# A change to a kernel

A Trainium2 kernel in raw Bass for eight cores. Each change is traced through the code before it is run; then its result is given, and at the end why.

## The inputs

The reference program's inputs, by name, type and shape, before any split over the cores:

~~~text
x: float32 [8, 224, 512]
ctx_1024: float32 [8, 750, 512]
L0_attn_Wq: float32 [512, 512]
L0_attn_Wkv_short: float32 [512, 1024]
L0_attn_Wkv_long: float32 [512, 1024]
L0_attn_Wo: float32 [512, 512]
L0_attn_mix_weight: float32 []
L0_attn_decay_factor: float32 []
L0_xattn_Wq: float32 [512, 512]
L0_xattn_Wkv: float32 [1024, 512]
L0_xattn_Wo: float32 [512, 512]
L0_ffn_router_w: float32 [512, 4]
L0_ffn_router_b: float32 [4]
L0_ffn_wq: float32 [4, 512, 512]
L0_ffn_bq: float32 [4, 512]
L0_ffn_wk: float32 [4, 512, 512]
L0_ffn_bk: float32 [4, 512]
L0_ffn_wv: float32 [4, 512, 512]
L0_ffn_bv: float32 [4, 512]
L0_ffn_wo: float32 [4, 512, 512]
L0_ffn_bo: float32 [4, 512]
~~~

## The kernel

This version passes the check below. Parts that the changes do not touch are left out, as marked.

~~~python
from contextlib import ExitStack
import concourse.bass as bass
from concourse import mybir
ALU = mybir.AluOpType
ACT = mybir.ActivationFunctionType
AX = mybir.AxisListType
F32 = mybir.dt.float32
F32R = mybir.dt.float32r
CORES, L, D, H, E, C = 8, 224, 512, 16, 4, 750
HD = D // H
T = L // 2
QT = L // T
KC = D // 128
M = KC
R = 128 // HD
# ... lines 16 to 23 left out
NPV = 2
SPLIT_ROWS = 3 * HD
DMA = 16
class BankRing:
# ... lines 28 to 30 left out
        self.ready = new_sem(f"{name}_bank_ready")
        self.free = [new_sem(f"{name}_bank_free{i}") for i in range(NA)]
    def bank(self, job):
        return self.tiles[self.at[job] % NA]
    def freed(self, job):
        return self.free[self.at[job] % NA]
def take_bank(pe, ring, job):
    if ring.at[job] >= NA:
        pe.wait_ge(ring.freed(job), ring.at[job] // NA)
def wait_done(eng, ring, job):
    eng.wait_ge(ring.ready, ring.at[job] + 1)
def wait_read(eng, ring, job):
    eng.wait_ge(ring.freed(job), ring.at[job] // NA + 1)
class Chain:
    def __init__(self, eng, sem):
        self.eng, self.sem, self.k = eng, sem, 0
    def link(self, ins):
        self.k += 1
        ins.then_inc(self.sem, 1)
        self.eng.wait_ge(self.sem, self.k)
# ... lines 51 to 58 left out
        self.loaded = s("loaded")
# ... lines 60 to 70 left out
        self.p_used = s("p_used")
        self.pv_free = s("pv_free")
        self.dve_chain = s("dve_chain")
        self.o_ready = s("o_ready")
# ... lines 75 to 87 left out
        mm = pe.matmul(o, a, b, start=(i == 0), stop=(i == len(products) - 1))
    return mm
def pe_channels(pe, ring, job, j, w, xnt, tiles=range(2)):
# ... lines 91 to 94 left out
        mm = pe_products(pe, ring.bank(job)[:, c * L:(c + 1) * L],
                         [([part[:, k, m * 128:(m + 1) * 128] for part in w], [part[:, k, :] for part in xnt])
                          for k in range(KC)])
# ... lines 98 to 113 left out
    job = (p * R + r) * (M // 2) + j
# ... lines 115 to 130 left out
def pe_value_products(pe, g, bank, r, t, ones, v, p, with_sums=True):
# ... lines 132 to 179 left out
def dve_rstd(dve, g, chain, c, n=1):
# ... lines 181 to 183 left out
    dve.tensor_scalar(c.veps[:], c.mean_var[:, :, 1], EPS, None, ALU.add).then_inc(g.root_in, 1)
# ... lines 185 to 196 left out
    job = (p * R + r) * (M // 2) + j
# ... lines 198 to 205 left out
def dve_residual(dve, chain, ring, stage, c):
    for q in range(QT):
        job = f"{stage}.out{q}"
        wait_done(dve, ring, job)
        dve.tensor_tensor(c.x_sb[:, q, :], c.x_sb[:, q, :], ring.bank(job)[0:T, :], ALU.add
                          ).then_inc(ring.freed(job), 1)
# ... lines 212 to 214 left out
def dve_norm_groups(dve, g, chain, pv, recip, weighted, o_sb, factors, ahead_of):
    o_chain = Chain(dve, g.o_ready)
    for p in range(g.passes):
        for r in range(R):
# ... lines 219 to 221 left out
            dve.wait_ge(g.p_used, (group + 1) * g.kt + g.slots)
            chain.link(dve.reciprocal(recip[:], bank[:, L:2 * L]))
            o = o_sb[:, r, :]
            dve.scalar_tensor_tensor(out=weighted[:] if p else o, in0=recip[:], scalar=factors[p],
                                     in1=bank[:, 0:L], op0=ALU.mult, op1=ALU.mult).then_inc(g.pv_free, 1)
# ... lines 227 to 229 left out
def dve_norm_split(dve, g, n, chain, o_chain, pv, recip, weighted, o_split, ahead_of):
    for r in range(R):
        bank = pv[r % NPV]
        ahead_of(r)
        dve.wait_ge(g.p_used, n * g.tiles + ((r + 1) * g.kt + g.slots))
        spans = [slice(0, L)] if r < R - 1 else [slice(q * T, (q + 1) * T) for q in range(QT)]
        for span in spans:
            high, low = o_split[:, 0, r, span], o_split[:, 1, r, span]
# ... lines 238 to 252 left out
def load_stack(eng, ready, r, stack, high, low, high_blocks, low_block):
    src = slice(HD * r, HD * (r + 1))
    for block in high_blocks:
        eng.dma_start(stack[HD * block:HD * (block + 1), r, :, :].bitcast(F32), high[src, :, :].bitcast(F32)
                      ).then_inc(ready, DMA)
    eng.dma_start(stack[HD * low_block:HD * (low_block + 1), r, :, :].bitcast(F32), low[src, :, :].bitcast(F32)
                  ).then_inc(ready, DMA)
Q_BLOCKS, K_BLOCKS = ((0, 2), 1), ((0, 1), 2)
WEIGHT_ORDER = [(0, 0), (0, 1), (0, 2), (1, 0), (1, 1), (1, 2), (0, 3), (2, 0), (2, 1),
                (2, 2), (3, 0), (3, 1), (1, 3), (3, 2), (2, 3), (3, 3)]
OUT_WEIGHT = 3
RAW_SLOTS = (3, 4, 0, 1, 2)
RAWS = len(RAW_SLOTS)
# ... lines 266 to 268 left out
def raw_landed(j):
    return DMA * sum(raw_parts(k) for k in range(j % RAWS, j + 1, RAWS))
class Common:
    def __init__(self, nc, ctx):
        def sb(name, shape, dt=F32):
            return ctx.enter_context(nc.sbuf_tensor(name, shape, dt))
        self.bank = [ctx.enter_context(nc.psum_tensor(f"bank{i}", [128, 512], F32)) for i in range(NA)]
        self.st_all = ctx.enter_context(nc.psum_tensor("st", [128, 2 * NST, 512], F32))
        self.st = [self.st_all[:, 2 * i:2 * i + 2, :] for i in range(NST)]
        self.pv = [ctx.enter_context(nc.psum_tensor(f"pv{i}", [128, 512], F32)) for i in range(NPV)]
# ... lines 279 to 283 left out
        self.inv = sb("inv", [T, QT])
        self.rstd = sb("rstd", [T, QT])
# ... lines 286 to 295 stand in the diff
        def new_sem(name):
            return ctx.enter_context(nc.semaphore(name))
# ... lines 298 to 300 left out
        along_scores = ["x.k0", "x.k1", "x.rk0", "x.k2", "x.rk1", "x.k3", "x.rk2", "x.k4"]
# ... lines 302 to 306 left out
        order = (["a.xnt0", "a.xnt1"] + split_a + values_a + along_scores + at_turn
# ... lines 308 to 312 left out
        ring = BankRing(c.bank, order, new_sem, "ax")
# ... lines 314 to 334 left out
        last_divided = new_sem("x_last_divided")
# ... lines 336 to 345 left out
        recip, weighted = sb("recip", [128, L]), sb("weighted", [128, L])
# ... lines 347 to 349 left out
        dist = sb("a_dist", [T, QT, L])
# ... lines 351 to 354 left out
        ctx_sb, rot = sb("x_ctx", [128, KC, C]), sb("x_rot", [128, 128])
        with ExitStack() as early_scope:
            w_halves = [[sb(f"a_w_{half}{i}", [128, KC, D], F32R, early_scope) for half in ("high", "low")]
                        for i in range(2)]
            xnt_parts = [sb(f"a_xnt_{half}", [128, KC, L], F32R, early_scope) for half in ("high", "low")]
        p_sb = sb("p", [128, a.slots, M, L])
        k_raw, k_high = sb("x_k_raw", [128, M, C]), sb("x_k_high", [128, M, C], F32R)
        cos, sin = sb("x_cos", [128, C]), sb("x_sin", [128, C])
        with ExitStack() as self_scope:
            high = {name: sb(f"a_{name}_high", [128, M, L], F32R, self_scope) for name in names_a}
            low = {name: sb(f"a_{name}_low", [128, M, L], F32R, self_scope) for name in names_a}
# ... lines 366 to 406 left out
        for i in range(R * group_tiles):
            x_order.append(("tile", i))
            left = jobs_x - first_mixed
            jobs = [("job", first_mixed + k) for k in range(i * left // mixed_tiles, (i + 1) * left // mixed_tiles)
                    if i < mixed_tiles]
            pair = [("pair", i // 2 - 2)] * (i >= 4 and i % 2 == 0)
# ... lines 413 to 416 left out
        x_order += [("pair", R * group_tiles // 2 - 2), ("values", R * group_tiles - 1)]
# ... lines 418 to 423 left out
        with nc.Block() as block:
            @block.sync
            def _(sp):
                def load(to, source, sem):
                    sp.dma_start(to, source).then_inc(sem, DMA)
# ... lines 429 to 431 left out
                load(knobs[:, 1:2], decay.partition_broadcast(128), knobs_loaded)
                load(a_w["q"], a_weights["q"], a_w_loaded["q"])
                load(a_w["ks"], a_weights["ks"], a_w_loaded["ks"])
                load(dist[:], dist_in, dist_loaded)
                for name in ("kl", "vs", "vl"):
                    load(a_w[name], a_weights[name], a_w_loaded[name])
# ... lines 438 to 443 stand in the diff
                    load(k_stacks[p][row:row + 1, :, :, :].rearrange("o r m n -> o (r m) n").bitcast(F32),
                         one_row[:, 0:L].unsqueeze(1).broadcast_to([1, R * M, L]), a_rows_set)
                wait_read(sp, ring, "a.ks1")
                for r in range(R):
                    load_stack(sp, a.stack_ready[r], r, q_stack, high["q"], low["q"], *Q_BLOCKS)
                    load_stack(sp, a.stack_ready[r], r, k_stacks[0], high["ks"], low["ks"], *K_BLOCKS)
                wait_done(sp, ring, values_a[-1])
# ... lines 451 to 453 left out
                wait_done(sp, ring, "a.kl1")
# ... lines 455 to 457 left out
                sp.wait_ge(a.p_used, a.tiles + a.slots)
# ... lines 459 to 461 left out
                sp.wait_ge(low_ready, len(context_keys))
                for r in range(R):
                    load_stack(sp, x.stack_ready[r], r, k_stack, k_high, k_raw, *K_BLOCKS)
                sp.wait_ge(q_low_ready, len(turned_queries))
                for r in range(R):
                    load_stack(sp, x.stack_ready[r], r, q_stack, q_high, q_raw, *Q_BLOCKS)
                for r in range(R):
                    wait_read(sp, ring, f"x.max{r}")
                    sp.dma_start(q_stack[x.max_row:x.max_row + 1, r, :, :].bitcast(F32),
                                 max_row[0:M, r % 2, :].bitcast(F32)).then_inc(x.max_in_stack, DMA)
                    for i in ((), (0,), (1,), (2, 3))[r]:
                        wait_done(sp, ring, along_x[-1])
                        load_expert_weight(sp, c, e_weights, i)
            @block.gpsimd
            def _(pool):
# ... lines 477 to 485 left out
                def cosines(job):
                    raw, _, cos_j, _, _ = rotated(job)
                    wait_done(pool, ring, job)
                    pool.tensor_tensor(raw, raw, cos_j, ALU.mult).then_inc(cos_ready, 1)
                def split_sum(job):
                    raw, high_part, _, _, _ = rotated(job)
                    done = turned.index(job) + 1
                    pool.wait_ge(summed, done)
                    pool.tensor_copy(high_part, raw).then_inc(x.high_ready, 1)
                    pool.wait_ge(x.high_ready, done)
                    pool.tensor_tensor(raw, raw, high_part.bitcast(F32), ALU.subtract).then_inc(low_ready, 1)
# ... lines 497 to 503 left out
                for k in range(x_pairs):
# ... lines 505 to 507 left out
                    pool.tensor_tensor(pair_space[k % len(pair_space)][0:CK], p_x[2 * k % x.slots][0:CK],
                                       p_x[(2 * k + 1) % x.slots][0:CK], ALU.add).then_inc(pair_added, 1)
            @block.scalar
            def _(act):
                act.sem_inc(a.exp_done, NST)
                def evacuate(job):
# ... lines 514 to 534 left out
                    act.copy(to, source).then_inc(ring.freed(job), 1)
# ... lines 536 to 540 left out
                def round_behind(job):
                    if job in split_behind:
                        name = split_behind[job]
                        act.wait_ge(a_w_loaded[name], DMA)
                        act.copy(a_w_parts[name][0][:], a_w[name]).then_inc(a_w_rounded, 1)
                evacuate_all(["a.xnt0", "a.xnt1"])
                wait_read(act, ring, "a.xnt1")
                act.copy(xnt_parts[0][:], xnt).then_inc(xnt_rounded, 1)
# ... lines 549 to 564 left out
                for job in turned_queries:
                    raw, high_part, _, _, _ = rotated(job)
# ... lines 567 to 580 left out
            def _(dve):
# ... lines 582 to 591 left out
                def rotate(job):
                    j = turned.index(job)
                    raw, _, _, _, size = rotated(job)
# ... lines 595 to 672 left out
                for i, job in enumerate(turned_queries):
                    raw, high_part, _, _, _ = rotated(job)
# ... lines 675 to 684 left out
                def divide(group):
                    dve.wait_ge(x.o_ready, len(halves) * (group + 1))
                    dve.tensor_tensor(o_sb[:, group, :], recip[:], c.pv[group % NPV][:, 0:L], ALU.mult
                                      ).then_inc(x.pv_free, 1)
# ... lines 689 to 714 left out
            def _(pe):
                pe.sem_inc(a.p_used, a.slots)
                pe.sem_inc(x.p_used, x.slots)
                def step(job, k):
# ... lines 719 to 729 left out
                    if job[2] == "r" and job[3] == "q":
# ... lines 731 to 733 left out
                        last = True
                    elif job[2] == "r":
                        mm = pe.matmul(bank[:, 0:HALF], rot[:], k_raw[:, j // 2, (j % 2) * HALF:(j % 2 + 1) * HALF],
                                       start=True, stop=True)
                        last = True
                    elif job[2] == "k":
                        m, part = j // 2, slice((j % 2) * HALF, (j % 2 + 1) * HALF)
                        last = k == KC - 1
                        mm = pe.matmul(bank[:, 0:HALF], x_w["k"][:, k, m * 128:(m + 1) * 128], ctx_sb[:, k, part],
                                       start=(k == 0), stop=last)
                    else:
                        last = k == KC - 1
# ... lines 746 to 760 left out
                for job in split_a:
# ... lines 762 to 765 left out
                    else:
                        pe.wait_ge(xnt_split, 1)
                        pe.wait_ge(a_w_split, split_weights.index(name) + 1)
                        pe_channels(pe, ring, job, j, a_w_parts[name], xnt_parts)
                for job in values_a:
                    name, j = job[2:-1], int(job[-1])
                    pe.wait_ge(a_w_split, split_weights.index(name) + 1)
# ... lines 773 to 789 left out
                pe.wait_ge(a.o_ready, R)
# ... lines 791 to 812 left out
                def turn(r):
                    pe.wait_ge(x.score_read, (r + 1) * group_jobs)
                    take_bank(pe, ring, f"x.max{r}")
                    for q in range(QT):
                        mm = pe.transpose(ring.bank(f"x.max{r}")[0:M, q * T:(q + 1) * T],
                                          c.neg_max[:, 0, q, M * r:M * (r + 1)], c.ident[0:T, 0:T])
                    mm.then_inc(ring.ready, 1)
                def score_tile(i):
                    r, t = divmod(i, group_tiles)
                    if t == 0:
                        pe.wait_ge(x.max_in_stack, DMA * (r + 1))
                    if i == 0:
                        pe.wait_ge(x.score_read, first_mixed - 1)
                    elif i <= mixed_tiles:
                        pe.wait_ge(x.exp_done, i)
                    elif i == mixed_tiles + 1:
                        pe.wait_ge(x.score_read, jobs_x)
                    else:
                        pe.wait_ge(x.exp_done, i - 1)
                    for m in range(M):
                        mm = pe.matmul(c.st[tile_slot(i)][0:CK, m // 2, (m % 2) * L:(m % 2 + 1) * L],
                                       k_stack[0:x.rows[0], r, m, t * CK:(t + 1) * CK], q_stack[0:x.rows[0], r, m, :],
                                       start=True, stop=True)
                    mm.then_inc(x.st_ready, 1)
                def value_tile(i):
                    r, t = divmod(i, group_tiles)
                    pe.wait_ge(x.exp_done, i + 1)
                    if t == 0 and r >= NPV:
                        pe.wait_ge(x.pv_free, r - 1)
                    pe_value_products(pe, x, c.pv[r % NPV], r, t, c.ones, v, p_x[i % x.slots], i // 2 >= x_pairs)
# ... lines 843 to 864 left out
                for q in range(QT):
                    pe.wait_ge(last_divided, q + 1)
                    pe_output(pe, ring, f"x.out{q}", q, [x_w["out"]], [o_sb])
def load_expert_weight(eng, c, weights, j):
    e, i = WEIGHT_ORDER[j]
    slot = j % RAWS
    to, sem = c.w[:, RAW_SLOTS[slot], :, :], c.raw_loaded[slot]
    if i != OUT_WEIGHT:
        eng.dma_start(to, weights[i][e, :, :, :]).then_inc(sem, DMA)
        return
# ... lines 875 to 881 stand in the diff
        def new_sem(name):
            return ctx.enter_context(nc.semaphore(f"e_{name}"))
        last = E - 1
        pairs = M // 2
        turns = QT * pairs
# ... lines 887 to 900 stand in the diff
        split_high, split = new_sem("split_high"), new_sem("split")
        logits_ready, logits_read = new_sem("logits_ready"), new_sem("logits_read")
# ... lines 903 to 906 left out
        w_rounded, w_ready = new_sem("w_rounded"), new_sem("w_ready")
        qk_ready, bo_added, stored = new_sem("qk_ready"), new_sem("bo_added"), new_sem("stored")
# ... lines 909 to 915 stand in the diff
        raw = sb("raw", [128, KC, L])
        xn = sb("xn", [T, QT, D])
        qk = {name: sb(name, [128, 2, M, L]) for name in "qk"}
        v = sb("v", [T, 2, QT, D])
        p_sb = sb("p", [128, slots, R, 2, L])
        o_split = sb("o_split", [128, 2, M, L], F32R)
        recip = sb("recip", [128, L])
# ... lines 923 to 929 stand in the diff
        top, total, above = (sb(name, [T, QT]) for name in ("top", "total", "above"))
        mask = sb("mask", [T, E, QT])
        one = sb("one", [T, 128])
        ones_row, diagonals = sb("ones_row", [T, 128], F32R), sb("diagonals", [T, E, QT, T], F32R)
        mask_row = sb("mask_row", [128, E, L], F32R)
# ... lines 935 to 938 left out
            return ap.rearrange("p e t -> p t e")
        def over_tokens(ap):
# ... lines 941 to 946 stand in the diff
                sp.dma_start(router_w_sb[:], router_w).then_inc(router_loaded, DMA)
                sp.dma_start(router_bias[:], router_b.partition_broadcast(T)).then_inc(router_loaded, DMA)
# ... lines 949 to 955 stand in the diff
                    load_expert_weight(sp, c, weights, j)
                for q in range(QT):
                    wait_read(sp, ring, f"{last}.out{q}")
                    sp.dma_start(out[q], c.x_sb[:, q, :]).then_inc(stored, DMA)
                sp.wait_ge(stored, QT * DMA)
            @block.gpsimd
# ... lines 962 to 968 stand in the diff
            @block.scalar
            def _(act):
                def round_weight(e, i):
                    j = WEIGHT_ORDER.index((e, i))
                    if e > 0:
                        wait_done(act, ring, f"{e - 1}." + ("q1", "k1", "v1", "out1")[i])
                    act.wait_ge(c.raw_loaded[j % RAWS], raw_landed(j))
                    act.copy(w_high[:, i], c.w[:, RAW_SLOTS[j % RAWS], :, :]).then_inc(w_rounded, 1)
                def channels(job):
                    e, name, j = int(job[0]), job[2], int(job[3])
                    wait_done(act, ring, job)
                    for a in range(2):
                        m = 2 * j + a
                        ins = act.activation(qk[name][:, e % 2, m, :], ring.bank(job)[:, a * L:(a + 1) * L],
                                             ACT.Identity, bias=bias[name][:, e, m:m + 1])
# ... lines 984 to 989 stand in the diff
                    if n >= slots:
                        act.wait_ge(p_used, 2 * (n - slots + 1))
                    act.activation(p_sb[0:T, n % slots].rearrange("p r a n -> p r (a n)"), c.st_all[0:T, :, 0:2 * L],
                                   ACT.Exp, bias=mask[:, e, i % QT:i % QT + 1], scale=scale).then_inc(exp_done, 1)
                round_weight(0, 0)
                st = c.st[0][:, :, 0:2 * L]
                act.wait_ge(turned, 1)
                act.copy(halves_of_banks(raw[:]), st).then_inc(raw_ready, 1)
                act.copy(halves_of_banks(xnt[:, 0, :, :]), st).then_inc(split_high, 1)
                round_weight(0, 1)
# ... lines 1000 to 1006 stand in the diff
                channels("0.k0")
                channels("0.k1")
                round_weight(1, 1)
                for i in range(2):
                    act.wait_ge(mask_spread, i + 1)
                    act.copy(mask_row[:, 2 * i:2 * i + 2, :].rearrange("p e n -> p (e n)"), c.pv[i][:, 0:2 * L]
                             ).then_inc(mask_copied, 1)
# ... lines 1014 to 1035 stand in the diff
                for q in range(QT):
                    ins = dve.tensor_scalar(xn[:, q, :], c.x_sb[:, q, :], c.mean_var[:, q, 0:1], c.rstd[:, q:q + 1],
                                            ALU.subtract, ALU.mult)
                ins.then_inc(normed, 1)
                chain.link(dve.tensor_reduce(pick32[:], c.ident[:].rearrange("p (r d) -> p d r", r=R), AX.X, ALU.add))
                dve.tensor_copy(picks[:], pick32[:, 0:M].unsqueeze(2).broadcast_to([128, M, T])).then_inc(picks_set, 1)
                dve.wait_ge(split_high, 1)
                dve.tensor_tensor(halves_of_banks(xnt[:, 1, :, :]), c.st[0][:, :, 0:2 * L],
                                  halves_of_banks(xnt[:, 0, :, :]).bitcast(F32), ALU.subtract).then_inc(split, 1)
# ... lines 1045 to 1048 left out
                for q in range(QT):
                    ins = dve.tensor_tensor(logits[:, :, q:q + 1], c.pv[1][0:T, q * E:(q + 1) * E].unsqueeze(2),
# ... lines 1051 to 1054 left out
                dve.tensor_tensor(shifted[:], logits[:], over_tokens(top[:]), ALU.subtract).then_inc(shifted_ready, 1)
# ... lines 1056 to 1064 left out
                dve.tensor_scalar(mask[:], rank[:], MASKED, -MASKED, ALU.mult, ALU.add).then_inc(mask_ready, 1)
                dve.wait_ge(mask_ready, 1)
                dve.tensor_tensor(diagonals[:].rearrange("p e q n -> p (e q) n"),
                                  c.ident[0:T, 0:T].unsqueeze(1).broadcast_to([T, E * QT, T]),
                                  mask[:].rearrange("p e q -> p (e q)").unsqueeze(2).broadcast_to([T, E * QT, T]),
                                  ALU.mult).then_inc(diagonal_ready, 1)
                dve.wait_ge(probs_ready, 1)
                chain.link(dve.tensor_reduce(total[:], per_token(probs[:]), AX.X, ALU.add))
# ... lines 1073 to 1079 stand in the diff
                    dve.tensor_reduce(neg_max[:, q, :, 2 * pair:2 * pair + 2],
                                      c.st_all[0:T, :, 0:2 * L].rearrange("p r (a n) -> p r a n", a=2),
                                      AX.X, ALU.max, negate=True).then_inc(score_read, 1)
# ... lines 1083 to 1102 stand in the diff
                                             op0=ALU.mult, op1=ALU.add).then_inc(ring.freed(job), 1)
                def divide(e, m):
                    bank = c.pv[m % NPV]
                    high, low = o_split[:, 0, m, :], o_split[:, 1, m, :]
                    pair, a = divmod(m, 2)
# ... lines 1108 to 1139 stand in the diff
            def _(pe):
# ... lines 1141 to 1146 stand in the diff
                    e, what, j = int(job[0]), job[2:-1], int(job[-1])
                    wait_weight(e, ["q", "k", "v", "out"].index(what))
# ... lines 1149 to 1155 stand in the diff
                def scores(e, j):
                    pair, q = divmod(j, QT)
                    n = turns * e + j
                    if j == 0:
                        pe.wait_ge(qk_ready, len(early) * (e + 1))
                        for job in early[1::2]:
                            wait_read(pe, ring, f"{e}.{job}")
                        if e:
                            pe.wait_ge(exp_done, n)
                    else:
                        pe.wait_ge(score_read, n)
                    for a in range(2):
                        m = 2 * pair + a
                        for r in range(R):
                            pe.matmul(c.st_all[0:T, r, a * L:(a + 1) * L],
                                      qk["q"][rows_of(r), e % 2, m, q * T:(q + 1) * T],
                                      qk["k"][rows_of(r), e % 2, m, :], start=True, stop=False)
                        for r in range(R):
                            mm = pe.matmul(c.st_all[0:T, r, a * L:(a + 1) * L], picks[rows_of(r), 0, :],
                                           mask_row[rows_of(r), e, :], start=False, stop=True)
                    mm.then_inc(score_ready, 1)
                def turn(e, pair):
                    pe.wait_ge(score_read, turns * e + QT * (pair + 1))
                    if pair:
                        pe.wait_ge(max_copied, pairs * e + pair)
                    elif e:
                        pe.wait_ge(o_ready, M * e - 1)
                    for q in range(QT):
                        mm = pe.transpose(c.pv[0][:, q * T:(q + 1) * T], neg_max[:, q].rearrange("p r d -> p (r d)"),
                                          c.ident[0:T, 0:T])
                    mm.then_inc(max_turned, 1)
                def score_tile(e, i):
                    pair, t = divmod(i, QT)
                    n = turns * e + i
                    if i == 0:
                        pe.wait_ge(max_copied, pairs * e + 1)
                        pe.wait_ge(score_read, turns * (e + 1))
                    else:
                        pe.wait_ge(exp_done, n)
                    if t == 0 and pair:
                        pe.wait_ge(max_copied, pairs * (e + 1))
                    for a in range(2):
                        m = 2 * pair + a
                        for r in range(R):
                            pe.matmul(c.st_all[0:T, r, a * L:(a + 1) * L],
                                      qk["k"][rows_of(r), e % 2, m, t * T:(t + 1) * T],
                                      qk["q"][rows_of(r), e % 2, m, :], start=True, stop=False)
                        for r in range(R):
                            mm = pe.matmul(c.st_all[0:T, r, a * L:(a + 1) * L], picks[rows_of(r), m, :],
                                           max_row[rows_of(r), pair, :], start=False, stop=True)
                    mm.then_inc(st_ready, 1)
                def value_tile(e, i):
                    pair, t = divmod(i, QT)
                    n = turns * e + i
                    if i == 0:
                        pe.wait_ge(max_copied, pairs * (e + 1))
                        for q in range(QT):
                            wait_read(pe, ring, f"{e}.v{q}")
                    pe.wait_ge(exp_done, n + 1)
# ... lines 1215 to 1221 stand in the diff
                                head = R * m + r
                                left = c.ones[0:T, :] if sums else v[:, e % 2, t, head * HD:(head + 1) * HD]
                                mm = pe.matmul(c.pv[m % NPV][rows_of(r), sums * L:(sums + 1) * L], left,
                                               p_sb[0:T, n % slots, r, a, :], start=(t == 0 and not sums),
                                               stop=(t == QT - 1), skip_group_check=True)
                        mm.then_inc(p_used, 1)
# ... lines 1228 to 1244 left out
                for i in range(2):
                    pe.matmul(c.pv[i][:, 0:2 * L], ones_row[:],
                              diagonals[:, 2 * i:2 * i + 2].rearrange("p e q n -> p (e q n)"), start=True, stop=True
                              ).then_inc(mask_spread, 1)
# ... lines 1249 to 1279 stand in the diff
    from concourse.bass_utils import run_bass_kernel_spmd
    nc = bacc.Bacc("TRN2", target_bir_lowering=False, num_devices=CORES)
    arrays = [{} for _ in range(CORES)]
    def declare(name, parts):
        parts = [np.ascontiguousarray(a) for a in parts]
        for core in range(CORES):
# ... lines 1286 to 1299 left out
    a_weights = {name: shared(f"a_w_{name}", a) for name, a in (
# ... lines 1301 to 1303 left out
    x_weights = {name: shared(f"x_w_{name}", a) for name, a in (
        ("q", rows(get("L0_xattn_Wq").T)), ("k", rows(wkv[:, :, 0].reshape(D, D))),
        ("v", rows(wkv[:, :, 1].reshape(D, D))), ("out", head_rows(np.ascontiguousarray(get("L0_xattn_Wo").T))))}
    e_weights = [shared(f"e_w_{name}", rows(get(f"L0_ffn_w{name}"))) for name in "qkv"]
    e_weights.append(shared("e_w_out", head_rows(get("L0_ffn_wo"))))
    place = np.arange(L)
    dist = np.abs(place[:, None] - place).astype(np.float32).reshape(QT, T, L).transpose(1, 0, 2)
    pair = np.arange(HD // 2, dtype=np.float32)
    theta = np.power(np.float32(10000.0), np.float32(2.0) * pair / np.float32(HD)).astype(np.float32)
    angle = (np.arange(C, dtype=np.float32)[:, None] / theta).astype(np.float32)
    cos, sin = (np.tile(np.repeat(f(angle), 2, axis=-1).T, (R, 1)).astype(np.float32) for f in (np.cos, np.sin))
    rot = np.zeros((128, 128), np.float32)
# ... lines 1316 to 1342 left out
~~~

## The check

Each version is built for the chip and then run in the instruction-level simulator with its race detector on. The run must end, and the outputs must be finite and agree with the reference within bounds. A version can fail by a data race, a semaphore race, a deadlock, NaN or inf, wrong values, a read of memory that it has not written, or a refusal by the build. The simulator fills memory that was never written with NaN and refuses most reads of bytes that still belong to an earlier tile. The race detector takes semaphore waits and drains, with what follows from them, as order. Queue order serves between TensorE's matmuls and transposes, except in the row-tile case below; on another engine it does not order a compute instruction's write after an earlier compute instruction's read, whatever the distance. It also counts as data races, when nothing orders them, two engines on one PSUM bank and 32-partition quadrant, reads included; two matmuls from different row tiles of one tiling mode into one bank and quadrant; and two Pool instructions in which different Q7 cores both read or both write the same 16 partitions, the cores being counted from each operand's start partition. A wait on an engine's compute instruction covers its earlier compute instructions. Most reads of SBUF or PSUM bytes last written under another tensor's name are refused, padding included.

## Change 1, to the kernel above

~~~diff
--- before.py
+++ after.py
@@ -286,10 +286,12 @@
         self.ident = sb("ident", [128, 128])
         self.ones = sb("ones", [128, HD])
         self.neg_max = sb("neg_max", [T, 2, QT, H])
+        self.value_bias = sb("value_bias", [128, E, M])
+        self.value_bias_loaded = ctx.enter_context(nc.semaphore("value_bias_loaded"))
         self.w = sb("w", [128, 5, KC, D])
         self.raw_loaded = [ctx.enter_context(nc.semaphore(f"raw_loaded{i}")) for i in range(RAWS)]
 def attentions(nc, c, x_in, a_weights, mix, decay, dist_in, ident_in, ctx_in, x_weights, cos_in, sin_in, rot_in,
-               e_weights):
+               e_weights, value_bias):
     with ExitStack() as ctx:
         def sb(name, shape, dt=F32, scope=ctx):
             return scope.enter_context(nc.sbuf_tensor(name, shape, dt))
@@ -438,6 +440,8 @@
                 load(x_w["k"], x_weights["k"], x_w_loaded["k"])
                 load(ctx_sb[:], ctx_in, ctx_loaded)
                 load(rot[:], rot_in, tables_loaded)
+                sp.dma_start(c.value_bias[:], value_bias.rearrange("e (m p) -> p e m", p=128),
+                             allow_slow_non_contiguous=True).then_inc(c.value_bias_loaded, DMA)
                 sp.wait_ge(constants_set, 3)
                 for p in range(2):
                     row = a.max_row + p
@@ -875,7 +879,7 @@
     for r in range(R):
         eng.dma_start(to[HD * r:HD * (r + 1), :, :],
                       weights[i][e, :, r, :].rearrange("(m d) n -> d m n", m=M)).then_inc(sem, DMA)
-def experts(nc, c, router_w, router_b, weights, bq_in, bk_in, bv_in, bo_in, out):
+def experts(nc, c, router_w, router_b, weights, bq_in, bk_in, bo_in, out):
     with ExitStack() as ctx:
         def sb(name, shape, dt=F32):
             return ctx.enter_context(nc.sbuf_tensor(f"e_{name}", shape, dt))
@@ -887,14 +891,17 @@
         slots = 3
         scale = 0.5
         early = ["q0", "q1", "k0", "k1"]
-        beside = {0: [["1.q0"], ["1.q1"], ["1.k0"], ["1.k1"]], last: [[], [f"{last - 1}.out0"], [f"{last - 1}.out1"], []]}
-        for e in range(1, last):
-            beside[e] = [[f"{e + 1}.q0", f"{e + 1}.q1"], [f"{e + 1}.k0"], [f"{e - 1}.out0", f"{e + 1}.k1"],
-                         [f"{e - 1}.out1"]]
+        beside_scores = [[[f"{e + 1}.{job}"] for job in early] for e in range(last)]
+        beside_scores.append([[], [f"{last}.v0"], [f"{last}.v1"], [f"{last - 1}.out0"]])
+        beside_tiles = [[["1.v0"], ["1.v1"], [], []]]
+        for e in range(1, last - 1):
+            beside_tiles.append([[f"{e - 1}.out0"], [f"{e - 1}.out1"], [f"{e + 1}.v0"], [f"{e + 1}.v1"]])
+        beside_tiles.append([[f"{last - 2}.out0"], [f"{last - 2}.out1"], [], []])
+        beside_tiles.append([[f"{last - 1}.out1"], [], [], []])
         order = [f"0.{job}" for job in early + ["v0", "v1"]]
         for e in range(E):
-            order += [job for jobs in beside[e] for job in jobs]
-            order += [f"{e + 1}.v0", f"{e + 1}.v1"] if e < last else [f"{last}.out0", f"{last}.out1"]
+            order += [job for jobs in beside_scores[e] + beside_tiles[e] for job in jobs]
+        order += [f"{last}.out0", f"{last}.out1"]
         ring = BankRing(c.bank, order, new_sem, "ring")
         loaded, router_loaded = new_sem("biases_loaded"), new_sem("router_loaded")
         normed, turned, raw_ready = new_sem("normed"), new_sem("turned"), new_sem("raw_ready")
@@ -909,7 +916,7 @@
         score_ready, score_read = new_sem("score_ready"), new_sem("score_read")
         max_turned, max_copied = new_sem("max_turned"), new_sem("max_copied")
         st_ready, exp_done, p_used = new_sem("st_ready"), new_sem("exp_done"), new_sem("p_used")
-        o_ready = new_sem("o_ready")
+        o_ready, last_divided, last_ready = new_sem("o_ready"), new_sem("last_divided"), new_sem("last_ready")
         chained = new_sem("dve_chain")
         w_high, w_low = (sb(f"w_{half}", [128, 4, KC, D], F32R) for half in ("high", "low"))
         xnt = sb("xnt", [128, 2, KC, L], F32R)
@@ -923,7 +930,7 @@
         neg_max = sb("neg_max", [T, QT, R, HD])
         max_row = sb("max_row", [128, pairs, L], F32R)
         bias = {"q": sb("bq", [128, E, M]), "k": sb("bk", [128, E, M])}
-        bv, bo = sb("bv", [T, E, D]), sb("bo", [T, E, D])
+        bv, bo = c.value_bias, sb("bo", [T, E, D])
         router_w_sb, router_bias = sb("router_w", [128, KC, E]), sb("router_bias", [T, E])
         logits, shifted, probs, gate, rank = (
             sb(name, [T, E, QT]) for name in ("logits", "shifted", "probs", "gate", "rank"))
@@ -941,6 +948,8 @@
             return ap.unsqueeze(1).broadcast_to([T, E, QT])
         def rows_of(r):
             return slice(HD * r, HD * (r + 1))
+        o_last = raw
+        last_parts = [(m, slice(0, L)) for m in range(M - 1)] + [(M - 1, slice(q * T, (q + 1) * T)) for q in range(QT)]
         with nc.Block() as block:
             @block.sync
             def _(sp):
@@ -949,7 +958,6 @@
                 sp.dma_start(bias["q"][:], bq_in).then_inc(loaded, DMA)
                 sp.dma_start(bias["k"][:], bk_in).then_inc(loaded, DMA)
                 sp.dma_start(bo[:], bo_in.partition_broadcast(T)).then_inc(loaded, DMA)
-                sp.dma_start(bv[:], bv_in.partition_broadcast(T)).then_inc(loaded, DMA)
                 for j in range(RAWS_EARLY, len(WEIGHT_ORDER)):
                     if j >= RAWS:
                         sp.wait_ge(w_ready, j - RAWS + 1)
@@ -962,7 +970,7 @@
             def _(pool):
                 pool.memset(neg_max[:], 0.0).then_inc(constants_set, 1)
                 pool.memset(one[:], 1.0).then_inc(constants_set, 1)
-                for j, (e, i) in enumerate(WEIGHT_ORDER):
+                for j, (e, i) in enumerate(WEIGHT_ORDER[:-1]):
                     pool.wait_ge(w_rounded, j + 1)
                     pool.tensor_tensor(w_low[:, i], c.w[:, RAW_SLOTS[j % RAWS], :, :], w_high[:, i].bitcast(F32),
                                        ALU.subtract).then_inc(w_ready, 1)
@@ -984,6 +992,15 @@
                         if a == 0:
                             ins.then_inc(qk_ready, 1)
                     ins.then_inc(ring.freed(job), 1)
+                def values(e, q):
+                    job = f"{e}.v{q}"
+                    wait_done(act, ring, job)
+                    act.copy(v[:, e % 2, q, :], ring.bank(job)[0:T, :]).then_inc(ring.freed(job), 1)
+                def add_value_bias(k):
+                    m, span = last_parts[k]
+                    act.wait_ge(last_divided, k + 1)
+                    act.activation(o_last[:, m, span], c.pv[m % NPV][:, span], ACT.Identity, bias=bv[:, last, m:m + 1]
+                                   ).then_inc(last_ready, 1)
                 def exps(e, i):
                     n = turns * e + i
                     act.wait_ge(st_ready, n + 1)
@@ -1000,7 +1017,8 @@
                 act.wait_ge(shifted_ready, 1)
                 act.activation(probs[:], shifted[:], ACT.Exp).then_inc(probs_ready, 1)
                 round_weight(0, 2)
-                act.wait_ge(loaded, 4 * DMA)
+                act.wait_ge(loaded, 3 * DMA)
+                act.wait_ge(c.value_bias_loaded, DMA)
                 channels("0.q0")
                 channels("0.q1")
                 round_weight(1, 0)
@@ -1014,22 +1032,30 @@
                 round_weight(1, 2)
                 round_weight(0, 3)
                 act.wait_ge(mask_ready, 1)
+                for q in range(QT):
+                    values(0, q)
                 for e in range(E):
                     if 0 < e < last:
                         round_weight(e + 1, 2)
-                    if e < last:
-                        channels(f"{e + 1}.q0")
-                        channels(f"{e + 1}.q1")
-                        if e + 2 < E:
-                            round_weight(e + 2, 0)
-                        channels(f"{e + 1}.k0")
-                        channels(f"{e + 1}.k1")
-                        if e + 2 < E:
-                            round_weight(e + 2, 1)
+                    for j in range(turns):
+                        for job in beside_scores[e][j]:
+                            if job[2] in "qk":
+                                channels(job)
+                            elif job[2] == "v":
+                                values(e, int(job[3]))
+                        if j % QT == 1 and e + 2 < E:
+                            round_weight(e + 2, j // QT)
                     for i in range(turns):
+                        if i == QT and e == 0:
+                            values(1, 0)
                         exps(e, i)
-                        if i == 0 and e > 0:
+                        if i == QT - 1 and 0 < e < last:
                             round_weight(e, 3)
+                        if i == turns - 1 and e < last - 1:
+                            for q in range(0 if e else 1, QT):
+                                values(e + 1, q)
+                for k in range(len(last_parts)):
+                    add_value_bias(k)
             @block.vector
             def _(dve):
                 chain, o_chain = Chain(dve, chained), Chain(dve, o_ready)
@@ -1073,7 +1099,8 @@
                 chain.link(dve.reciprocal(total[:], total[:]))
                 chain.link(dve.tensor_tensor(probs[:], probs[:], over_tokens(total[:]), ALU.mult))
                 chain.link(dve.tensor_tensor(gate[:], probs[:], rank[:], ALU.mult))
-                dve.wait_ge(loaded, 4 * DMA)
+                dve.wait_ge(loaded, 3 * DMA)
+                dve.wait_ge(c.value_bias_loaded, DMA)
                 def maxima(e, j):
                     pair, q = divmod(j, QT)
                     dve.wait_ge(score_ready, turns * e + j + 1)
@@ -1083,20 +1110,17 @@
                 def max_rows(e, pair):
                     dve.wait_ge(max_turned, pairs * e + pair + 1)
                     dve.tensor_copy(max_row[:, pair, :], c.pv[0][:, 0:L]).then_inc(max_copied, 1)
-                def values(e, q):
-                    job = f"{e}.v{q}"
-                    wait_done(dve, ring, job)
-                    dve.tensor_tensor(v[:, e % 2, q, :], ring.bank(job)[0:T, :], bv[:, e, :], ALU.add
-                                      ).then_inc(ring.freed(job), 1)
                 def add_output_bias(e):
                     for q in range(QT):
                         if e:
-                            wait_read(dve, ring, f"{e - 1}.out{q}")
+                            dve.wait_ge(bo_added, QT * (e - 1) + (q + 1))
                         dve.scalar_tensor_tensor(out=c.x_sb[:, q, :], in0=bo[:, e, :], scalar=gate[:, e, q:q + 1],
                                                  in1=c.x_sb[:, q, :], op0=ALU.mult, op1=ALU.add).then_inc(bo_added, 1)
                 def add_output(e, q):
                     job = f"{e}.out{q}"
-                    dve.wait_ge(bo_added, QT * e + (q + 1))
+                    if e:
+                        wait_read(dve, ring, f"{e - 1}.out{q}")
+                    dve.wait_ge(bo_added, QT * E)
                     wait_done(dve, ring, job)
                     dve.scalar_tensor_tensor(out=c.x_sb[:, q, :], in0=ring.bank(job)[0:T, :],
                                              scalar=gate[:, e, q:q + 1], in1=c.x_sb[:, q, :],
@@ -1108,32 +1132,39 @@
                     dve.wait_ge(p_used, 2 * (turns * e + QT * (pair + 1) - 1) + a + 1)
                     chain.link(dve.reciprocal(recip[:], bank[:, L:2 * L]))
                     chain.link(dve.tensor_tensor(bank[:, 0:L], recip[:], bank[:, 0:L], ALU.mult))
-                    chain.link(dve.tensor_copy(high, bank[:, 0:L]))
-                    o_chain.link(dve.tensor_tensor(low, bank[:, 0:L], high.bitcast(F32), ALU.subtract))
-                values(0, 0)
-                values(0, 1)
+                    chain.link(dve.tensor_scalar(high, bank[:, 0:L], bv[:, e, m:m + 1], None, ALU.add))
+                    o_chain.link(dve.scalar_tensor_tensor(out=low, in0=bank[:, 0:L], scalar=bv[:, e, m:m + 1],
+                                                          in1=high.bitcast(F32), op0=ALU.add, op1=ALU.subtract))
+                def divide_last(k):
+                    m, span = last_parts[k]
+                    bank = c.pv[m % NPV]
+                    pair, a = divmod(m, 2)
+                    dve.wait_ge(p_used, 2 * (turns * last + QT * (pair + 1) - 1) + a + 1)
+                    chain.link(dve.reciprocal(recip[:, span], bank[:, L:2 * L][:, span]))
+                    dve.tensor_tensor(bank[:, span], recip[:, span], bank[:, span], ALU.mult).then_inc(last_divided, 1)
+                    dve.wait_ge(last_divided, k + 1)
                 for e in range(E):
                     maxima(e, 0)
+                    if e:
+                        divide(e - 1, 2)
                     maxima(e, 1)
+                    if e:
+                        divide(e - 1, 3)
                     max_rows(e, 0)
-                    if e == last:
-                        add_output(e - 1, 0)
                     maxima(e, 2)
-                    if 0 < e < last:
-                        add_output(e - 1, 0)
                     maxima(e, 3)
-                    if e:
-                        add_output(e - 1, 1)
                     max_rows(e, 1)
-                    add_output_bias(e)
+                    if e == 0:
+                        for other in range(E):
+                            add_output_bias(other)
+                    else:
+                        for q in range(QT):
+                            add_output(e - 1, q)
                     if e < last:
-                        values(e + 1, 0)
-                    divide(e, 0)
-                    divide(e, 1)
-                    if e < last:
-                        values(e + 1, 1)
-                    divide(e, 2)
-                    divide(e, 3)
+                        divide(e, 0)
+                        divide(e, 1)
+                for k in range(len(last_parts)):
+                    divide_last(k)
                 for q in range(QT):
                     add_output(last, q)
             @block.tensor
@@ -1141,6 +1172,8 @@
                 w = [[half[:, i, :, :] for half in (w_high, w_low)] for i in range(4)]
                 xnt_parts = [xnt[:, half, :, :] for half in range(2)]
                 o_parts = [o_split[:, half, :, :] for half in range(2)]
+                last_weight = WEIGHT_ORDER.index((last, OUT_WEIGHT))
+                w_last = c.w[:, RAW_SLOTS[last_weight % RAWS], :, :]
                 def wait_weight(e, i):
                     pe.wait_ge(w_ready, WEIGHT_ORDER.index((e, i)) + 1)
                 def do(job):
@@ -1149,7 +1182,7 @@
                     if what == "v":
                         pe_values(pe, ring, job, j, w[2], xnt_parts, T)
                     elif what == "out":
-                        pe.wait_ge(o_ready, M * (e + 1))
+                        pe.wait_ge(o_ready, M * e + M)
                         pe_output(pe, ring, job, j, w[3], o_parts)
                     else:
                         pe_channels(pe, ring, job, j, w["qk".index(what)], xnt_parts)
@@ -1215,7 +1248,9 @@
                     for a in range(2):
                         m = 2 * pair + a
                         g = M * e + m
-                        if t == 0 and g >= NPV:
+                        if t == 0 and e == last and pair:
+                            pe.wait_ge(last_ready, m - NPV + 1)
+                        elif t == 0 and g >= NPV:
                             pe.wait_ge(o_ready, g - NPV + 1)
                         for sums in range(2):
                             for r in range(R):
@@ -1249,31 +1284,46 @@
                 do("0.v0")
                 do("0.v1")
                 pe.wait_ge(mask_copied, 2)
+                def last_output(k):
+                    m, span = last_parts[k]
+                    pe.wait_ge(last_ready, k + 1)
+                    for q in range(span.start // T, span.stop // T):
+                        job = f"{last}.out{q}"
+                        if m == 0:
+                            take_bank(pe, ring, job)
+                        mm = pe.matmul(ring.bank(job)[0:T, :], o_last[:, m, q * T:(q + 1) * T], w_last[:, m, :],
+                                       start=(m == 0), stop=(m == M - 1))
+                        if m == M - 1:
+                            mm.then_inc(ring.ready, 1)
                 for e in range(E):
                     for j in range(turns):
-                        scores(e, j)
                         if j == QT:
                             turn(e, 0)
-                        for job in beside[e][j]:
+                        scores(e, j)
+                        if j == 0 and e:
+                            value_tile(e - 1, turns - 1)
+                        for job in beside_scores[e][j]:
                             do(job)
-                    score_tile(e, 0)
-                    turn(e, 1)
-                    if e < last:
-                        do(f"{e + 1}.v0")
-                    for i in range(1, turns):
+                    for i in range(turns):
                         score_tile(e, i)
-                        if i == turns - 1 and e < last:
-                            do(f"{e + 1}.v1")
-                        value_tile(e, i - 1)
-                    value_tile(e, turns - 1)
-                for q in range(QT):
-                    do(f"{last}.out{q}")
+                        if i == 0:
+                            turn(e, 1)
+                        for job in beside_tiles[e][i]:
+                            do(job)
+                        if i:
+                            value_tile(e, i - 1)
+                pe.wait_ge(c.raw_loaded[last_weight % RAWS], raw_landed(last_weight))
+                last_output(0)
+                last_output(1)
+                value_tile(last, turns - 1)
+                for k in range(2, len(last_parts)):
+                    last_output(k)
 def decoder_layer(nc, x, ctx_t, a_weights, mix, decay, dist, ident, x_weights, cos, sin, rot, router_w, router_b,
                   e_weights, bq, bk, bv, bo, out):
     with ExitStack() as ctx:
         c = Common(nc, ctx)
-        attentions(nc, c, x, a_weights, mix, decay, dist, ident, ctx_t, x_weights, cos, sin, rot, e_weights)
-        experts(nc, c, router_w, router_b, e_weights, bq, bk, bv, bo, out)
+        attentions(nc, c, x, a_weights, mix, decay, dist, ident, ctx_t, x_weights, cos, sin, rot, e_weights, bv)
+        experts(nc, c, router_w, router_b, e_weights, bq, bk, bo, out)
 def kernel(**inputs):
     import numpy as np
     import concourse.bacc as bacc
~~~

### Trace

1. Diff, hunk by hunk.
   - `Common`: adds `value_bias` [128, E, M] and a semaphore, filled by one SP DMA in `attentions`.
   - `experts`: drops `bv_in`. `beside` becomes `beside_scores` and `beside_tiles`, so the bank ring order changes.
   - New semaphores `last_divided` and `last_ready`. `bv` aliases `c.value_bias`, `o_last` aliases `raw`, and `last_parts` lists five spans.
   - SP loses the bv load, and `loaded` waits fall to 3·DMA. Pool skips the last weight.
   - ACT takes over `values`, gains `add_value_bias`, and its loop is reordered.
   - DVE: `values` removed, output biases all added at expert 0, `divide` adds the bias, `divide_last` is new, and `divide(e-1, 2)` and `divide(e-1, 3)` move into the next expert.
   - PE: `turn` goes before `scores`, the last value tile moves to the next expert, `value_tile` waits on `last_ready`, and `last_output` is new.

2. Value bias: do layout and load agree? Head `R*m + r`, element d sits at partition 32r+d, column m, so its channel is 128m+32r+d. `"e (m p) -> p e m"` with p=128 gives channel 128m+p, the same. Softmax weights are divided by their sum, so adding the bias after the division gives the same value. ACT and DVE both wait `c.value_bias_loaded` for DMA, the full 16. The DMA has 128×16 one-element runs, about 128 per engine if k is 16, far below 65,535. Whether the keyword `allow_slow_non_contiguous` is accepted cannot be read from the printed code. `loaded` now receives three DMAs (bias q, bias k, bo), which matches 3·DMA.

3. Ring order. PSUM has 8 banks: `st_all` indexed by R=4 gives 4, `pv` 2, so NA is at most 2. The order is 0's six jobs, then per expert scores jobs and tile jobs, then 3.out0, 3.out1. PE runs `beside_scores[e][j]`, then `beside_tiles[e][i]`, in that order, and `last_output(0)` takes out0, then out1. With two banks, 1.v0 (index 10) needs 1.k0 freed by ACT `channels`, which comes earlier in ACT's loop. 2.v0 needs 0.out0 freed by `add_output(0, 0)`, which precedes `divide(1, 0)` on DVE and only needs 0.out0 done. No cycle there.

4. Weights. ACT rounds (0,0),(0,1),(0,2),(1,0),(1,1),(1,2),(0,3), then at e=0 (2,0),(2,1); at e=1 (2,2),(3,0),(3,1),(1,3); at e=2 (3,2),(2,3). That is `WEIGHT_ORDER[:-1]` exactly, 15 entries, as Pool's loop has. `round_weight(1, 3)` waits for 0.out1, which PE issues in `beside_tiles[1][1]`, after `score_tile(1, 1)`; ACT has already run `exps(1, 1)`. Entry 15 is loaded into slot 15 % 5 = 0 after `w_ready >= 11`, hence after Pool's read of entry 10 there. PE waits `raw_landed(15)`. The fp32 raw weight and fp32 `o_last` form one matmul with matching types.

5. Value buffers. `values(e + 1, q)` overwrites the half read by `value_tile(e - 1, ...)`. PE issues (e-1)'s last value tile after `scores(e, 0)`, before the job (e+1).v0 whose `ring.ready` ACT awaits, and matmuls complete in program order. Expert 0: `values(0, q)` runs before the loop and `value_tile(0, 0)` waits for its reads. Expert 3's values run inside `beside_scores[3]`. All halves are filled first.

6. `pv` handover, middle trip e=1. `turn(1, 0)` writes `pv[0]` after `o_ready >= 3`, that is after `divide(0, 2)`, the last user of `pv[0]`. DVE reaches it after `maxima(1, 0)`, whose scores precede `value_tile(0, 3)` on PE. `divide(0, 3)` needs `p_used >= 8`, which that value tile supplies. `value_tile(1, 0)` waits `max_copied >= 4`, so both row copies from `pv[0]` are over. `o_split` is rewritten by `divide(1, 0)` only after `add_output(0, 1)` waited for 0.out1. These orders hold.

7. Output biases. `add_output_bias(other)` for e≥1 waits `bo_added >= 2(e-1)+q+1`, the same q's previous write. `add_output` waits for all 8, and for the previous expert's freed bank. `x_sb` stays ordered.

8. Last expert, first parts. `last_parts` is (0, 0:224), (1, 0:224), (2, 0:224), (3, 0:112), (3, 112:224). DVE k=0 works on `pv[0]`, k=1 on `pv[1]`. ACT k=0 reads `pv[0]` after `last_divided >= 1`. `value_tile(3, 2)` waits `last_ready >= 1` for m=2 and `>= 2` for m=3, so PE does not enter a bank ACT still reads. DVE k=2 awaits p_used 2·(12+4-1)+0+1 = 31, which follows those waits.

9. Last expert, final two parts: do DVE and ACT meet in one bank? Both k=3 and k=4 have m=3, so `c.pv[m % NPV]` is `pv[1]`, one [128, 512] fp32 tensor, exactly one bank. DVE k=3 multiplies into `bank[:, 0:112]` and increments `last_divided` to 4. It then runs `dve.wait_ge(last_divided, k + 1)`, which is met by its own instruction. For k=4 the `p_used` wait is already met at 32, and it issues `dve.reciprocal(recip[:, span], bank[:, L:2 * L][:, span])`, reading `pv[1]` on all 128 partitions.
   ACT k=3 has `act.wait_ge(last_divided, k + 1)`, that is 4, and then reads `c.pv[m % NPV][:, span]`, also `pv[1]` on all 128 partitions. Its completion is `last_ready` 4.

10. Can anything order those? DVE never waits `last_ready`: `divide_last` waits only `p_used`, `chain` and `last_divided`, and `add_output(last, ...)` comes after the loop. ACT k=3 does not wait for k=4. The same release that frees ACT frees DVE. Disjoint columns do not help: the Trainium skill's PSUM page says two engines on one bank and quadrant collide at different addresses too, read against read included. DVE k=4's multiply also writes that bank. Parts 0 to 2 alternate banks, so only this split escapes the scheme.

11. Remaining: `last_output` starts out0 and out1 in separate banks at m=0 and signals each at m=3 after `last_ready` 4 and 5. Reuse of `raw` as `o_last` comes long after the router's reads. The 64-byte growth cannot be totalled, as most allocations are left out.

12. Weighing: the build and the earlier experts show no fault in the printed lines. In the tail, ACT's bias read of `pv[1]` for the first half and DVE's reciprocal and multiply for the second half are unordered on every schedule, and the detector counts that as a PSUM bank conflict. The forecast is a data race. The unseen keyword of the new DMA is the main alternative, a build refusal.

Verdict before the run: it fails with a data race (chance of passing: 5 in 100).

### Result

The version failed with a data race.

~~~text
PsumBankConflict: PSUM bank conflict (core 0): DVE READ(pv1) and the earlier Activation READ(pv1) both use PSUM bank 7, partitions 0-31, and nothing orders them: the earlier instruction is Activation instruction #162 and engine DVE is only synchronized with Activation instructions through #160.
Prior Instruction I-2306 : ACT Activation wait:S[e_last_divided]>=4 out=[dt.float32@e_raw_set+672:[[896, 128], [1, 112]]] in=[dt.float32@pv1_set:[[512, 128], [1, 112]], dt.float32@value_bias_set+15:[[16, 128], [1, 1]], 1, 0] func=ActivationFunctionType.Identity  update:S[e_last_ready]++1
Current Instruction I-2592 : DVE Reciprocal wait:S[e_p_used]>=32 out=[dt.float32@e_recip_set+112:[[224, 128], [1, 112]]] in=[dt.float32@pv1_set+336:[[512, 128], [1, 112]]]  update:S[e_dve_chain]++1
~~~

## Trying a fix

Steps 9 and 10 found it: Activation #162 (I-2306, `last_divided` >= 4) and DVE reciprocal I-2592 (`p_used` >= 32) share `pv1`, bank 7. A repair can hold part 4's reciprocal for `last_ready` 4; only that part reuses its predecessor's bank.

~~~diff
--- before.py
+++ after.py
@@ -1141,4 +1141,6 @@
                     pair, a = divmod(m, 2)
                     dve.wait_ge(p_used, 2 * (turns * last + QT * (pair + 1) - 1) + a + 1)
+                    if span.start:
+                        dve.wait_ge(last_ready, k)
                     chain.link(dve.reciprocal(recip[:, span], bank[:, L:2 * L][:, span]))
                     dve.tensor_tensor(bank[:, span], recip[:, span], bank[:, span], ALU.mult).then_inc(last_divided, 1)
~~~

Only part 4 has a nonzero `span.start`, so DVE waits for `last_ready` 4, the completion of ACT's part 3, before touching `pv1` again. ACT part 3 needs only `last_divided` 4, already posted, so no cycle forms. Parts 2 and 3 stay ordered through `value_tile` and `p_used`. No space or count changes. What remains is a fault in the last output matmuls or the final additions that this race hid; the printed lines show none. Chance of passing: 90 in 100.

The patched version passed the check.

The run confirms that ordering part 4 behind `last_ready` 4 removes the conflict, and the check reported no other fault; the patched version was not run on a chip. The patch cures the fault. It gives up the overlap of part 4's reciprocal with ACT's part 3 read, while parts 0 to 3 get no new wait. Leaving m=3 unsplit in `last_parts` should also cure it, but would give up the split; no run tested that.

## Why change 1 failed

The rule that decides it, from the Trainium skill's PSUM page and from the check, is that two engines on one bank and quadrant must be ordered, reads and different columns included.

Before the change nothing in the last expert let ACT read `pv`: DVE's `divide` did all of its own reads and writes there and left the result in `o_split`. The change brought ACT in. Parts 0 and 1 are the first in the last expert that ACT reads in their banks. Parts 2 and 3 stayed safe because PE's `pe.wait_ge(last_ready, m - NPV + 1)` stands before the value tiles whose `p_used` DVE awaits; part 4 has no value tile of its own between it and part 3.

A chip would be harmed if the accesses overlap: the page reports a collision error and wrong data even for ACT and DVE reads. That was not run for this kernel.

The trace in hindsight. Steps 9 and 10 decided it, and they hold: two parts share `pv1`, and DVE has no `last_ready` wait between them. Recounts agree: `p_used` 31 for k=2 and 32 for k=3 and k=4, and `pv[0]`, `pv[1]`, `pv[0]`, `pv[1]`, `pv[1]` for the five parts. The result settles the doubt in step 2: the build accepted `allow_slow_non_contiguous`, since instructions ran. Step 11 left the space total open because allocations are left out; the build fitted. The trace named no second fault, and the patched version passed without showing one.

To carry over. When a change splits work on one PSUM tile into column spans and hands each span from VectorE to ScalarE, check that VectorE's next access to the same bank and 32-partition quadrant is ordered after ScalarE's read, directly or through another engine, because disjoint columns do not separate engines.
